# A change to a kernel

A Trainium2 kernel in raw Bass. Each change is traced through the code before it is run; then its result is given, and at the end why.

## The inputs

From the reference program:

~~~python
kernel_name = 'mk_gps_d1_gnn_r16_01db31'
~~~

The reference program's inputs, by name, type and shape:

~~~text
x: float32 [3125, 256]
src: int32 [53125]
dst: int32 [53125]
edge_weight: float32 [53125]
L0_gnn_W: float32 [256, 256]
L0_gnn_b: float32 [256]
L0_mix_Wq: float32 [256, 256]
L0_mix_Wk: float32 [256, 256]
L0_mix_Wv: float32 [256, 256]
L0_mix_Wm: float32 [256, 256]
L0_mix_W1: float32 [512, 512]
L0_mix_W2: float32 [512, 256]
L0_mix_g1: float32 [256]
L0_mix_b1: float32 [256]
L0_mix_g2: float32 [256]
L0_mix_b2: float32 [256]
L0_ffn_gate_w: float32 [256, 16]
L0_ffn_gate_b: float32 [16]
L0_ffn_w1: float32 [16, 256, 512]
L0_ffn_w2: float32 [16, 256, 512]
L0_ffn_w3: float32 [16, 512, 256]
~~~

## The kernel

This version passes the check below. Parts that the changes do not touch are left out, as marked.

~~~python
from contextlib import ExitStack
import concourse.bass as bass
from concourse import mybir
ALU = mybir.AluOpType
ACT = mybir.ActivationFunctionType
F32 = mybir.dt.float32
BF16 = mybir.dt.bfloat16
I32 = mybir.dt.int32
AX = mybir.AxisListType.X
DVE = (mybir.EngineType.DVE,)
PE = (mybir.EngineType.PE,)
SP = (mybir.EngineType.SP,)
P = 128
# ... lines 14 to 17 left out
def gps_layer(nc, x, src, dst, edge_weight, gnn_W, gnn_b, Wq, Wk, Wv, Wm, W1, W2, g1, b1, g2, b2,
              gate_w, gate_b, ew1, ew2, ew3, out):
    N, C = x.shape
# ... lines 21 to 25 left out
    NG = 13
    COLS = -(-E // P)
    GE = COLS // NG
    GT = GE
    LAST_ROW = E - (P - 1) * COLS
    BINS = NT
    CROSS = BINS - 1
    STEPS = GT + CROSS
    FIELDS = 3
# ... lines 35 to 42 stand in the diff
    RING = 4
    UNITS = GT // 2 + PAIRS
    HID = W1.shape[1]
    HC = HID // P
    NE = gate_w.shape[1]
    EH = ew1.shape[2]
    EHC = EH // P
    ETILES = (2 * N + NE * (P - 1)) // P
    HD = C // HEADS
# ... lines 52 to 58 stand in the diff
    with ExitStack() as ctx:
        def sb(name, shape, dt=F32):
            return ctx.enter_context(nc.sbuf_tensor(name, shape, dt))
        def sem(name):
            return ctx.enter_context(nc.semaphore(name))
        xnT = sb("xnT", [P, KC, NT * P])
        agg = sb("agg", [P, NT, C])
        arena = sb("arena", [P, 2 * GT * C])
        rows = [arena[:, h * GT * C:(h + 1) * GT * C].rearrange("p (t c) -> p t c", c=C) for h in range(2)]
        xn = arena[:, 0:NT * C].rearrange("p (t c) -> p t c", c=C)
        ident = sb("ident", [P, P])
        iota = sb("iota", [P, P])
        iota_all = sb("iota_all", [P, NT * P])
        before = sb("before", [P, P])
        after = sb("after", [P, P])
        ones = sb("ones", [P, P])
# ... lines 75 to 92 left out
        slots = sb("slots", [P, 2, NT], I32)
        slot_parts = sb("slot_parts", [P, 2, 2, NT], I32)
        token = sb("token", [P, NT, 2])
        token_tile = sb("token_tile", [P, ETILES])
        token_of = sb("token_of", [P, ETILES], I32)
        spare_row = sb("spare_row", [P, 1])
        gates = sb("gates", [P, 2, NT])
        owner = sb("owner", [1, ETILES], I32)
# ... lines 101 to 105 left out
        edge_i = sb("edge_i", [P, 2, COLS], I32)
        edge = sb("edge", [P, FIELDS, COLS])
        bin_f = edge_i[:, 1, :].bitcast(F32)
        in_bin = sb("in_bin", [P, BINS, GE])
        count = sb("count", [P, 1 + BINS * GE])
        in_tile = sb("in_tile", [P, CH, GT])
        record = [sb(f"record{k}", [P, CH, FIELDS, GT]) for k in range(2)]
        in_slot = [sb(f"in_slot{k}", [P, CH, P]) for k in range(2)]
        place_i = sb("place_i", [P, 3, GE], I32)
        place_f = sb("place_f", [P, GE])
# ... lines 116 to 130 stand in the diff
                at[0] = start
            a = arena[:, at[0]:at[0] + slots_ * width].rearrange("p (s c) -> p s c", c=width)
            at[0] += slots_ * width
            return a
        y_ring = ring(C, 2 * U, GT * C)
        k_neg = ring(C)
        keys_of = ring(C)
        assert at[0] <= 2 * GT * C
# ... lines 139 to 144 left out
        assert at[0] <= 2 * GT * C
# ... lines 146 to 156 left out
        assert e_end + NT * P <= 2 * GT * C
# ... lines 158 to 160 left out
        back_at = sb("back_at", [P, ETILES], I32)
# ... lines 162 to 169 left out
            for s in shape:
                n *= s
            a = arena[:, r_at[0]:r_at[0] + n]
            r_at[0] += n
            if len(shape) == 2:
                a = a.rearrange("p (a b) -> p a b", b=shape[1])
            return a if dt == F32 else a.bitcast(dt)
# ... lines 177 to 184 stand in the diff
        gnn_turned, gnnT_ready = sem("gnn_turned"), sem("gnnT_ready")
        xn_turned, xnT_kept, ky_made, y_kept, k_exp, k_ready = sem("xn_turned"), sem("xnT_kept"), sem("ky_made"), sem("y_kept"), sem("k_exp"), sem("k_ready")
# ... lines 187 to 193 stand in the diff
        ring_att, ring_msg, ring_msgT, ring_msgT_sb = sem("ring_att"), sem("ring_msg"), sem("ring_msgT"), sem("ring_msgT_sb")
        ring_mm, ring_n1, ring_n1T, ring_n1T_sb = sem("ring_mm"), sem("ring_n1"), sem("ring_n1T"), sem("ring_n1T_sb")
        ring_h, ring_h_sb, ring_h2, ring_h2_read = sem("ring_h"), sem("ring_h_sb"), sem("ring_h2"), sem("ring_h2_read")
        ring_x1 = sem("ring_x1")
        ring_n3, n3_stored, ring_n3T, ring_n3T_sb, ring_gate, logits_made = sem("ring_n3"), sem("n3_stored"), sem("ring_n3T"), sem("ring_n3T_sb"), sem("ring_gate"), sem("logits_made")
        ring_var = [sem(f"ring_var{n}") for n in range(3)]
        ring_std = [sem(f"ring_std{n}") for n in range(3)]
        logits_neg, exp_ready, choice_counts, choice_prefix, slots_ready = sem("logits_neg"), sem("exp_ready"), sem("choice_counts"), sem("choice_prefix"), sem("slots_ready")
        etiles_made, row_numbers, tile_numbers = sem("etiles_made"), sem("row_numbers"), sem("tile_numbers")
        places_made, tokens_summed, tokens_ready = sem("places_made"), sem("tokens_summed"), sem("tokens_ready")
        e_weights = [sem(f"e_weights{s}") for s in range(WS)]
        e_rows = [sem(f"e_rows{s}") for s in range(WS)]
        e_turned, e_feat, e_h1, e_h2, e_silu, e_hidden, e_out, e_out_sb = (
            sem("e_turned"), sem("e_feat"), sem("e_h1"), sem("e_h2"), sem("e_silu"), sem("e_hidden"), sem("e_out"), sem("e_out_sb"))
        e_added = sem("e_added")
        x1_stored, gates_made, gates_summed, gates_ready, out_written = sem("x1_stored"), sem("gates_made"), sem("gates_summed"), sem("gates_ready"), sem("out_written")
# ... lines 210 to 213 left out
        def tile_of(a, i, j):
            return a[:].rearrange("p (a b) c -> p a b c", b=U)[:, bass.ds(i, 1), j, :].rearrange("p a c -> p (a c)")
        def xnT_of(k, i, j):
            return xnT[:, k, :].rearrange("p (a b c) -> p a b c", b=U, c=P)[:, bass.ds(i, 1), j, :].rearrange("p a c -> p (a c)")
        def edges_of(a, g, k=None):
            first = g * GE + (0 if k is None else k * CH)
            return a[:, first:first + (GE if k is None else CH)]
        count_begin = count[:, 0:BINS * GE].rearrange("p (b c) -> p b c", c=GE)[:, :, 0]
        count_end = count[:, 1:1 + BINS * GE].rearrange("p (b c) -> p b c", c=GE)[:, :, GE - 1]
        x_tiles = x[0:(NT - 1) * P, :].rearrange("(t p) c -> p t c", p=P)
        def evictions(g, unit):
            return g * EVICTS + (2 * unit + 2 if unit < GT // 2 else GT + unit - GT // 2 + 1)
        def evictions_before(g, unit):
            return evictions(g, unit - RING) if unit >= RING else evictions(g - 1, unit - RING + UNITS)
        def bank_of(g, unit):
            return bank[(g * UNITS + unit) % RING]
        block = ctx.enter_context(nc.Block())
        @block.sync
        def _(sp):
# ... lines 233 to 250 left out
            for a, b in ((bias_row[:, 0, :], b2), (bias_row[:, 1, :], gnn_b)):
                sp.dma_start(a, b.rearrange("(a c) -> a c", a=1).to_broadcast([P, C])).then_inc(biases_loaded, 16)
            loads = [(wq[:, :, :], Wq.rearrange(chunks, p=P)), (wm[:, :, :], Wm.rearrange(chunks, p=P)),
                     (w1[:, :, :], W1.rearrange(chunks, p=P)),
                     (w2[:, :, :], W2.rearrange(chunks, p=P)), (gw[:, :, :], gate_w.rearrange(chunks, p=P)),
                     (g2r[:, :], g2.rearrange("(a c) -> a c", a=1).to_broadcast([P, C])),
                     (gate_row[:, :], gate_b.rearrange("(a c) -> a c", a=1).to_broadcast([P, NE]))]
# ... lines 258 to 288 left out
            def e_owner(q, s):
                return nc.values_load(owner[0:1, :].rearrange("p (a b) -> p a b", b=WS)[:, bass.ds(q, 1), s], engines=SP,
                                   min_val=0, max_val=NE - 1,
                                   skip_runtime_bounds_check_because="it is a minimum with NE - 1 of a count")
            def e_load_weights(e, s, kinds):
                for w, b, k in kinds:
                    sp.dma_start(w[s].rearrange("p (k n) -> p k n", k=k),
                                 b.rearrange("e (k p) n -> e p k n", p=P)[bass.ds(e, 1), :, :, :].rearrange("e p k n -> (e p) k n"))\
# ... lines 297 to 324 left out
        def _(act):
# ... lines 326 to 331 left out
                act.wait_ge(var_ready, i + 1)
                act.activation(x_root[:, 0, own], x_stat[:, own, 7], ACT.Sqrt, bias=epsc[:, 0:1]).then_inc(std_ready, 1)
            def slot_hot(g, k):
                act.wait_ge(places_ready, g + 1)
                if g * CHUNKS + k >= 2:
                    act.wait_ge(reordered, g * CHUNKS + k - 1)
                for c in range(CH):
# ... lines 339 to 344 stand in the diff
                    act.wait_ge(xn_turned, t + 1)
                    act.activation(xnT[:, :, t * P:(t + 1) * P], bank[j][:, 0:C].rearrange("p (k c) -> p k c", k=KC), ACT.Copy)\
                        .then_inc(xnT_kept, 1)
            x_roots(0)
            x_roots(1)
            act.wait_ge(gnn_turned, 1)
            act.activation(wky[:, :, C:2 * C], bank[6][:, :].rearrange("p (k n) -> p k n", k=KC), ACT.Copy).then_inc(gnnT_ready, 1)
            keep_turned(0)
            x_roots(2)
            slot_hot(0, 0)
            slot_hot(0, 1)
            x_roots(3)
            slot_hot(0, 2)
            x_roots(4)
            slot_hot(0, 3)
            for i in range(TURNS):
                for j in range(U):
                    t = i * U + j
                    act.wait_ge(ky_made, t + 1)
                    if i >= 1:
                        act.wait_ge(k_ready, t - U + 1)
                    act.activation(k_neg[:, j, :], bank[j][:, 0:C], ACT.Relu, scale=-1.0)
                    if i >= 2 and j == 0:
                        act.wait_ge(y_stored[i % 2], 16 * (i // 2))
# ... lines 369 to 383 stand in the diff
                act.wait_ge(ring_qneg, ready(i * U + j))
                act.nop(nofuse=True)
                act.activation(neg[:, j, :], neg[:, j, :], ACT.Exp).then_inc(ring_qexp, 1)
            def copy_out(i, j, produced, b, to, done):
                act.wait_ge(produced, ready(i * U + j))
                act.nop(nofuse=True)
                act.activation(to, bank[b][:, 0:C], ACT.Copy).then_inc(done, 1)
# ... lines 391 to 396 left out
            def n1_turned(i, j):
                act.wait_ge(ring_n1T, ready(i * U + j))
                act.nop(nofuse=True)
                for k in range(KC):
                    last = act.activation(feat[:, j, k * P:(k + 1) * P], bank[j][:, k * P:(k + 1) * P], ACT.Identity,
                                          scale=g1c[:, k:k + 1], bias=b1c[:, k:k + 1])
# ... lines 403 to 407 left out
            def dense(i, past):
# ... lines 409 to 418 left out
                for j in range(U):
# ... lines 420 to 422 left out
                    if past is not None:
# ... lines 424 to 439 left out
            for c in range(2):
                act.wait_ge(etiles_made, c + 1)
                act.activation(numbered[:, c, :, 0, :], in_etile[:, c, :, :], ACT.Copy, scale=token[:, 0, 0:1]).then_inc(row_numbers, 1)
# ... lines 443 to 451 left out
        def _(pool):
# ... lines 453 to 455 left out
            pool.memset(agg[:, NT - 1, :], 0.0)
            pool.drain().then_inc(zero_pad, 1)
            pool.memset(epsc[:, :], LN_EPS)
            pool.memset(ones[:, :], 1.0)
            pool.memset(ident[:, :], 0.0)
            pool.memset(before[:, :], 1.0)
            pool.memset(after[:, :], 1.0)
# ... lines 463 to 471 stand in the diff
            pool.affine_select(out=before[:, :], in_=before[:, :], compare_op=ALU.is_gt, fill=0.0, base=0,
                               pattern=[[1, P]], channel_multiplier=-1)
            pool.affine_select(out=after[:, :], in_=after[:, :], compare_op=ALU.is_gt, fill=0.0, base=0,
                               pattern=[[-1, P]], channel_multiplier=1)
# ... lines 476 to 481 stand in the diff
            pool.iota(token[:, :, 0], [[0, NT]], base=0, channel_multiplier=1, allow_small_or_imprecise_dtypes=True)
            pool.iota(token[:, :, 1], [[1, NT]], base=1, channel_multiplier=0, allow_small_or_imprecise_dtypes=True)
            pool.iota(spare_row[:, :], [[0, 1]], base=N + P, channel_multiplier=1, allow_small_or_imprecise_dtypes=True)
            pool.wait_ge(biases_loaded, 32)
            pool.tensor_tensor(bias_row[:, 0, :], bias_row[:, 0, :], bias_row[:, 1, :], ALU.add)
            for i in range(TURNS):
                own = slice(i * U, (i + 1) * U)
                pool.wait_ge(xn_ready, i + 1)
                pool.tensor_tensor(agg[:, own, :], agg[:, own, :], xn[:, own, :], ALU.add)
                pool.drain()
                pool.tensor_tensor(agg[:, own, :], agg[:, own, :], bias_row[:, 0, :].unsqueeze(1).to_broadcast([P, U, C]), ALU.add)
            pool.drain().then_inc(base_ready, 1)
            def gather(g):
                h = g % 2
                pool.wait_ge(list_ready, g + 1)
                if g >= 2:
                    pool.wait_ge(met, (g - 1) * STEPS)
                for t in range(GT):
                    pool.indirect_dma_start(rows[h][:, t, :], None, y_rows,
                                            bass.IndirectOffsetOnAxis(ap=gather_i[h][:, t:t + 1], axis=0)).then_inc(gathered[h][t // GC], 16)
# ... lines 502 to 504 left out
            for g in range(NG):
                gather(g)
            for c in range(2):
                pool.wait_ge(etiles_made, c + 1)
                pool.tensor_tensor(numbered[:, c, :, 1, :], in_etile[:, c, :, :],
                                   token[:, :, 1].unsqueeze(2).to_broadcast([P, NT, ETILES]), ALU.mult).then_inc(tile_numbers, 1)
            def e_gather(n):
                pool.indirect_dma_start(e_x[:, n % WS, :], None, n3_rows, bass.IndirectOffsetOnAxis(ap=token_of[:, n:n + 1], axis=0))\
                    .then_inc(e_rows[n % WS], 16)
            def e_add(n):
# ... lines 515 to 517 left out
                pool.indirect_dma_start(sum_rows, bass.IndirectOffsetOnAxis(ap=back_at[:, n:n + 1], axis=0), e_y[:, n % 2, :], None,
                                        compute_op=ALU.add).then_inc(e_added, 16)
# ... lines 520 to 531 left out
        def _(pe):
# ... lines 533 to 536 left out
            def turn(j, a, b=None):
                for k in range(KC):
                    last = pe.transpose(bank[j if b is None else b][:, k * P:(k + 1) * P], a[:, j, k * P:(k + 1) * P], ident[:, :])
                return last
            def project(j, w, n):
                for k in range(KC):
                    last = pe.matmul(bank[j][:, 0:n], feat[:, j, k * P:(k + 1) * P], w[:, k, 0:n],
                                     start=(k == 0), stop=(k == KC - 1))
                return last
            pe.wait_ge(consts_ready, 1)
# ... lines 547 to 556 stand in the diff
                pe.wait_ge(slot_hot_ready, g * CHUNKS + k + 1)
                if k == 0:
                    pe.matmul(bins_of_tiles, ones[0:BINS, :], meets[:, :], start=True, stop=True)
                for c in range(CH):
# ... lines 561 to 566 stand in the diff
                    t = i * U + j
                    if i >= 1:
                        pe.wait_ge(k_ready, t - U + 1)
                        pe.wait_ge(y_kept, t - U + 1)
                    for k in range(KC):
                        last = pe.transpose(bank[j][:, k * P:(k + 1) * P], xn[:, t, k * P:(k + 1) * P], ident[:, :])
                    last.then_inc(xn_turned, 1)
            def project_ky(i):
# ... lines 575 to 580 left out
            def sum_xk(i):
                for j in range(U):
# ... lines 583 to 588 left out
                    for m in range(KC):
                        last = pe.matmul(bank[6][:, m:m + 1], keys_of[0:tokens, j, m * P:(m + 1) * P], ones[0:tokens, 0:1],
# ... lines 591 to 594 left out
            for m in range(KC):
                for k in range(KC):
                    last = pe.transpose(bank[6][:, k * C + m * P:k * C + (m + 1) * P], gnn_raw[:, m, k * P:(k + 1) * P], ident[:, :])
            last.then_inc(gnn_turned, 1)
            turn_xn(0)
            pe.wait_ge(gnnT_ready, 1)
            for i in range(TURNS):
                project_ky(i)
                if i == 0:
# ... lines 604 to 609 stand in the diff
                sum_xk(i)
                if i >= 1:
                    reorder(1, i - 1)
            pe.wait_ge(xk_ready, 1)
            for m in range(KC):
                for k in range(KC):
                    last = pe.matmul(bank[6][:, (m + 1) * P:(m + 2) * P], XK[:, k, m * P:(m + 1) * P], wv[:, k, m * P:(m + 1) * P],
                                     start=(k == 0), stop=(k == KC - 1))
            last.then_inc(kv_made, 1)
            def add_up(g):
                h = g % 2
                pe.wait_ge(list_ready, g + 1)
# ... lines 622 to 634 stand in the diff
                _, row_of = nc.values_load_multi_w_load_instructions(
                    cross_row[h][0:1, :], engines=PE, min_val=0, max_val=GT - 1,
                    skip_runtime_bounds_check_because="tiles are clipped when the list is made")
# ... lines 638 to 647 stand in the diff
                        reorder(g + 2, (b + 6) // 8)
            for g in range(NG):
                add_up(g)
            pe.wait_ge(weights_loaded, 16 * 11)
            pe.wait_ge(evicted, NG * EVICTS)
            pe.wait_ge(kvd_ready, 1)
            def query(i, j):
# ... lines 655 to 708 left out
            def dense(i, past):
                for j in range(U):
                    query(i, j)
                if past is not None:
# ... lines 713 to 721 left out
                for j in range(U):
# ... lines 723 to 725 left out
                    if past is not None:
# ... lines 727 to 739 left out
            pe.matmul(bank[7][:, 32:32 + NE], ones[:, :], tiny[:, 0, 0:NE], start=True, stop=True).then_inc(choice_prefix, 1)
# ... lines 741 to 757 left out
            def e_turn(n, q, s):
# ... lines 759 to 762 left out
                for k in range(KC):
                    last = pe.transpose(bank[4 + h][:, k * P:(k + 1) * P], e_x[:, s, k * P:(k + 1) * P], ident[:, :])
# ... lines 765 to 802 left out
        def _(dve):
# ... lines 804 to 816 left out
            def x_norm(i):
# ... lines 818 to 821 left out
                for t in range(i * U, (i + 1) * U):
                    last = dve.tensor_scalar(xn[:, t, :], agg[:, t, :], x_stat[:, t, 6:7], x_root[:, 1, t:t + 1],
                                             ALU.subtract, ALU.mult)
                last.then_inc(xn_ready, 1)
            def count_bins(g):
                dve.tensor_tensor(in_bin[:, :, :], edges_of(bin_f, g).unsqueeze(1).to_broadcast([P, BINS, GE]),
                                  iota[:, 0:BINS].unsqueeze(2).to_broadcast([P, BINS, GE]), ALU.is_equal)
                dve.drain()
                flat = in_bin[:, :, :].rearrange("p b c -> p (b c)")
                dve.tensor_tensor_scan(count[:, 1:1 + BINS * GE], flat, flat, 0.0, ALU.add, ALU.max).then_inc(counts_ready, 1)
            def find_places(g):
                dve.wait_ge(prefix_ready, g + 1)
                places = count[:, 1:1 + BINS * GE].rearrange("p (b c) -> p b c", c=GE)
                dve.scalar_tensor_tensor(places, cross_before.unsqueeze(2).to_broadcast([P, BINS, GE]), -1.0, places,
                                         ALU.add, ALU.add)
                dve.tensor_copy(ends[:, :], ends_col)
                dve.drain()
                dve.tensor_tensor(places, places, in_bin[:, :, :], ALU.mult)
                dve.tensor_scalar(meets[:, :], tile_start[:, :], ends[:, 0:1], None, ALU.is_ge)
                dve.drain()
                with nc.allow_low_precision(reason="each sum is one whole number and zeros"):
                    dve.tensor_reduce(place_i[:, 0, :], places.rearrange("p b c -> p c b"), AX, ALU.add)
# ... lines 844 to 847 left out
                dve.tensor_scalar(place_f[:, :], place_i[:, 2, :], -1.0, None, ALU.mult).then_inc(places_ready, 1)
            def make_records(g, k):
                own = slice(k * CH, (k + 1) * CH)
                dve.drain()
                dve.tensor_tensor(in_tile[:, :, :], place_i[:, 1, own].unsqueeze(2).to_broadcast([P, CH, GT]),
                                  iota[:, 0:GT].unsqueeze(1).to_broadcast([P, CH, GT]), ALU.is_equal)
                dve.drain()
                if g * CHUNKS + k >= 2:
                    dve.wait_ge(reordered, g * CHUNKS + k - 1)
                for f in range(FIELDS):
                    last = dve.tensor_tensor(record[k % 2][:, :, f, :], in_tile[:, :, :],
                                             edges_of(edge[:, f, :], g, k).unsqueeze(2).to_broadcast([P, CH, GT]), ALU.mult)
                last.then_inc(record_ready, 1)
            def make_list(g):
                h = g % 2
                field = [in_order[:, f * GT:(f + 1) * GT] for f in range(FIELDS)]
                dve.wait_ge(reordered, (g + 1) * CHUNKS)
                dve.drain()
                dve.tensor_copy(gather_i[h][:, :], field[1])
                dve.tensor_copy(node[h][:, 0:GT], field[0])
                dve.tensor_copy(weight[h][:, 0:GT], field[2])
# ... lines 869 to 883 stand in the diff
                    dve.wait_ge(k_exp, t + 1)
                    if i >= 1:
                        dve.wait_ge(xk_added, t - U + 1)
                    dve.scalar_tensor_tensor(keys_of[:, j, :], bank[j][:, 0:C], 0.0, k_neg[:, j, :], ALU.max, ALU.add).then_inc(k_ready, 1)
            x_stats(0)
            dve.wait_ge(edges_loaded, 96)
            dve.tensor_copy(edge[:, 0, :], edge_i[:, 0, :])
# ... lines 891 to 906 left out
            x_norm(2)
            make_records(0, 2)
            x_stats(4)
            x_norm(3)
            make_records(0, 3)
            x_norm(4)
            keys(0)
# ... lines 914 to 919 stand in the diff
            make_records(1, 1)
            make_records(1, 2)
            keys(3)
# ... lines 923 to 936 stand in the diff
                dve.wait_ge(evicted, g * EVICTS + t)
                dve.tensor_tensor(own, bank_of(g, t // 2)[:, (t % 2) * C:(t % 2 + 1) * C], own, ALU.add).then_inc(evicted, 1)
            def evict_pair(g, a):
                own = agg[:, 2 * a + 1:2 * a + 3, :].rearrange("p t c -> p (t c)")
                dve.wait_ge(met, g * STEPS + GT + 2 * a + 2)
                dve.wait_ge(evicted, g * EVICTS + GT + a)
                dve.tensor_tensor(own, bank_of(g, GT // 2 + a), own, ALU.add).then_inc(evicted, 1)
# ... lines 944 to 979 stand in the diff
                    make_list(g + 2)
            dve.wait_ge(base_ready, 1)
            for g in range(NG):
                add_up(g)
                if g == 0:
                    dve.wait_ge(kv_made, 1)
                    for m in range(KC):
                        dve.tensor_scalar(KV[:, m, 0:P], bank[6][:, (m + 1) * P:(m + 2) * P], 1.0 / N, None, ALU.mult)
# ... lines 988 to 995 left out
            def queries(i):
                for j in range(U + 2):
# ... lines 998 to 1001 left out
                    if j >= 2:
# ... lines 1003 to 1005 left out
                        dve.scalar_tensor_tensor(wide[:, t, 0:C], bank[t][:, 0:C], 0.0, neg[:, t, :], ALU.max, ALU.add).then_inc(ring_qelu, 1)
            def messages(i):
                for j in range(U + 2):
                    if j >= 2:
                        t = j - 2
                        both = bank[t][:, 0:KC * (P + HPC)].rearrange("p (m c) -> p m c", m=KC)
                        for m in range(KC):
                            last = dve.scalar_tensor_tensor(
                                tok[:, t, m * P:(m + 1) * P].rearrange("p (a d) -> p a d", a=HPC),
                                both[:, m, 0:P].rearrange("p (a d) -> p a d", a=HPC), float(N),
                                tiny[:, 1, (t % 2) * KC * HPC + m * HPC:(t % 2) * KC * HPC + (m + 1) * HPC].unsqueeze(2)
                                .to_broadcast([P, HPC, HD]), ALU.mult, ALU.mult)
# ... lines 1018 to 1022 left out
                    if j < U:
# ... lines 1024 to 1027 left out
                        dve.tensor_scalar(z, both[:, :, P:P + HPC], ATT_EPS, None, ALU.add)
                    dve.drain()
            def layer_norm(n, i, produced, source, result):
                for j in range(U + 2):
                    if j < U:
                        if produced is not None:
# ... lines 1034 to 1046 left out
            def plain(n, source, to, done, wait=None):
                def result(j):
                    t = j - 1
                    if 0 <= t < U:
                        if wait is not None:
                            wait(t)
                        dve.tensor_scalar(to[:, t, :], source(t), stat[:, n, t, 6:7], stat[:, n, t, 9:10], ALU.subtract, ALU.mult)\
                            .then_inc(done, 1)
                return result
            def residual(i):
                def result(j):
                    if 1 <= j < U + 1:
                        t = j - 1
                        dve.scalar_tensor_tensor(tok[:, t, :], bank[t][:, 0:C], stat[:, 1, t, 6:7], g2r[:, :], ALU.subtract, ALU.mult)\
                            .then_inc(ring_h2_read, 1)
                    if j >= 2:
                        t = j - 2
                        dve.scalar_tensor_tensor(tile_of(agg, i, t), tok[:, t, :], stat[:, 1, t, 9:10], tile_of(agg, i, t), ALU.mult, ALU.add)\
                            .then_inc(ring_x1, 1)
                return result
            def last_norm_and_gate(i):
# ... lines 1068 to 1075 left out
                dve.tensor_tensor(logits[:, :, :].rearrange("p (a b) e -> p a b e", b=U)[:, bass.ds(i, 1), :, :]
                                  .rearrange("p a b e -> p (a b) e"),
                                  bank[7][:, 0:U * NE].rearrange("p (b e) -> p b e", b=U),
                                  gate_row[:, :].unsqueeze(1).to_broadcast([P, U, NE]), ALU.add).then_inc(logits_made, 1)
            def dense(i, past):
# ... lines 1081 to 1084 left out
                if past is not None:
# ... lines 1086 to 1097 left out
            iota_e = iota[:, 0:NE].unsqueeze(1).to_broadcast([P, NT, NE])
            def wide_of(a):
                return a.unsqueeze(2).to_broadcast([P, NT, NE])
# ... lines 1101 to 1104 left out
            dve.tensor_reduce(total, logits[:, :, :], AX, ALU.add)
# ... lines 1106 to 1108 left out
            dve.tensor_tensor(logits[:, :, :], logits[:, :, :], wide_of(total), ALU.mult)
            dve.drain()
            for c, chosen in ((0, hot1), (1, hot2)):
# ... lines 1112 to 1115 left out
                dve.scalar_tensor_tensor(cand, cand, float(NE), iota_e, ALU.mult, ALU.add)
# ... lines 1117 to 1119 left out
                dve.tensor_tensor(chosen, iota_e, wide_of(pick), ALU.is_equal)
                dve.drain()
                if c == 0:
                    dve.scalar_tensor_tensor(logits[:, :, :], hot1, -2.0, logits[:, :, :], ALU.mult, ALU.add)
                    dve.drain()
            dve.tensor_tensor(total, gates[:, 0, :], gates[:, 1, :], ALU.add)
# ... lines 1126 to 1128 left out
            for c in range(2):
                dve.tensor_tensor(gates[:, c, :], gates[:, c, :], total, ALU.mult)
# ... lines 1131 to 1141 left out
            dve.tensor_tensor(cand, hot1, hot2, ALU.add)
            dve.drain()
            dve.tensor_tensor(taken, cand.rearrange(by_expert), valid[:, :].unsqueeze(1).to_broadcast([P, NE, NT]), ALU.mult)
# ... lines 1145 to 1147 left out
            dve.tensor_tensor_scan(run[:, 1:1 + NE * NT], flat, flat, 0.0, ALU.add, ALU.max)
# ... lines 1149 to 1153 left out
            tiles_i = routing(NE, dt=I32)
            dve.tensor_scalar(tiles_i, bank[7][:, 32:32 + NE], float(P - 1), None, ALU.add)
# ... lines 1156 to 1160 left out
            dve.tensor_tensor_scan(tiny[:, 2, 0:NE], tiny[:, 1, 0:NE], tiny[:, 1, 0:NE], 0.0, ALU.add, ALU.max)
# ... lines 1162 to 1164 left out
            dve.scalar_tensor_tensor(tiny[:, 3, 0:NE], tiny[:, 3, 0:NE], float(P), begin, ALU.mult, ALU.subtract)
            dve.drain()
            dve.tensor_tensor(tiny[:, 3, 0:NE], bank[7][:, 0:NE], tiny[:, 3, 0:NE], ALU.add)
            dve.drain()
            spot = run[:, 0:NE * NT].rearrange("p (e t) -> p e t", t=NT)
            dve.tensor_tensor(spot, spot, tiny[:, 3, 0:NE].unsqueeze(2).to_broadcast([P, NE, NT]), ALU.add)
            dve.drain()
            for c, chosen in ((0, hot1), (1, hot2)):
                dve.tensor_tensor(taken, spot, chosen.rearrange(by_expert), ALU.mult)
                dve.drain()
                dve.tensor_reduce(first, taken.rearrange("p e t -> p t e"), AX, ALU.add)
# ... lines 1176 to 1179 left out
            dve.tensor_tensor(over[0:1], tiny[0:1, 2, 0:NE].unsqueeze(1).to_broadcast([1, ETILES, NE]),
                              iota[0:1, 0:ETILES].unsqueeze(2).to_broadcast([1, ETILES, NE]), ALU.is_le)
            dve.drain()
            last_of = routing(ETILES)
            dve.tensor_reduce(last_of[0:1], over[0:1], AX, ALU.add)
            dve.drain()
            dve.tensor_scalar(last_of[0:1], last_of[0:1], float(NE - 1), None, ALU.min)
# ... lines 1187 to 1192 left out
            for part, to, n, done in ((1, in_etile, ETILES, etiles_made), (0, in_place, P, places_made)):
                for c in range(2):
                    dve.tensor_tensor(to[:, c, :, :], slot_parts[:, part, c, :].unsqueeze(2).to_broadcast([P, NT, n]),
                                      iota[:, 0:n].unsqueeze(1).to_broadcast([P, NT, n]), ALU.is_equal).then_inc(done, 1)
            def gated_slots(c):
                for n in range(3):
                    dve.tensor_tensor(gated[:, c, :, n, :], in_etile[:, c, :, :],
                                      gate_piece[:, c, n, :].unsqueeze(2).to_broadcast([P, NT, ETILES]), ALU.mult).then_inc(gates_made, 1)
# ... lines 1201 to 1204 left out
            dve.tensor_scalar(token_tile[:, :], bank[6][:, ETILES:2 * ETILES], -1.0, None, ALU.add)
            dve.drain()
            dve.scalar_tensor_tensor(token_tile[:, :], token_tile[:, :], float(P), bank[6][:, 0:ETILES], ALU.mult, ALU.add)
# ... lines 1208 to 1213 left out
            dve.scalar_tensor_tensor(back_at[:, :], unused[:, :], spare_row[:, 0:1], token_tile[:, :], ALU.mult, ALU.add)
# ... lines 1215 to 1217 left out
            for n in (1, 0):
                dve.drain()
                dve.tensor_tensor(slot_gate[:, :], summed[:, n, :], slot_gate[:, :], ALU.add)
# ... lines 1221 to 1226 left out
            def e_gated(n, h):
# ... lines 1228 to 1231 left out
                dve.tensor_tensor(e_hid[:, h, :], bank[2 + h][:, :], e_act[:, h, :], ALU.mult).then_inc(e_hidden, 1)
            def e_result(n, n_half, h):
                dve.wait_ge(e_out, n + 3)
                if n_half is not None:
                    dve.wait_ge(e_added, 32 * n_half + 16 * h - 16)
                dve.nop(nofuse=True)
                gate_of = (slot_gate[:, n:n + 1] if isinstance(n, int) else
                           slot_gate[:, :].rearrange("p (a b) -> p a b", b=2)[:, bass.ds(n_half, 1), h])
                dve.tensor_scalar(e_y[:, h, :], bank[6 + h][:, 0:C], gate_of, None, ALU.mult).then_inc(e_out_sb, 1)
# ... lines 1241 to 1276 left out
~~~

## The check

Each version is built for the chip and then run in the instruction-level simulator with its race detector on. The run must end, and the outputs must be finite and agree with the reference within bounds. A version can fail by a data race, a semaphore race, a deadlock, NaN or inf, wrong values, a read of memory that it has not written, or a refusal by the build. The simulator fills memory that was never written with NaN and refuses most reads of bytes that still belong to an earlier tile.

## Change 1, to the kernel above

~~~diff
--- before.py
+++ after.py
@@ -35,8 +35,9 @@
     CH = 8
     CHUNKS = GE // CH
     GC = 4
-    HOTS = 8
-    LEAD = 4
+    HB = 8
+    ROW_BATCHES = GT // HB
+    BATCHES = STEPS // HB
     MLOAD = 16
     PAIRS = CROSS // 2
     EVICTS = GT + PAIRS
@@ -52,7 +53,7 @@
     HPC = P // HD
     WS = 4
     assert NT == U * TURNS and GE * NG == COLS and 0 < LAST_ROW <= COLS and ETILES % WS == 0
-    assert GE % CH == 0 and GT % GC == 0 and GT % MLOAD == 0 and CROSS % 2 == 0 and CROSS <= 32
+    assert GE % CH == 0 and GT % GC == 0 and GT % HB == 0 and CROSS % HB == 0 and GT % MLOAD == 0 and CROSS % 2 == 0 and CROSS <= 32
     y_rows = nc.dram_tensor("y_rows", [N, C], F32).ap()
     n3_rows = nc.dram_tensor("n3_rows", [N, C], F32).ap()
     sum_rows = nc.dram_tensor("sum_rows", [N + P, C], F32).ap()
@@ -116,15 +117,18 @@
         ends = sb("ends", [BINS, 1])
         tile_start = sb("tile_start", [BINS, GT])
         meets = sb("meets", [BINS, GT])
-        start_i = sb("start_i", [1, 3, CROSS], I32)
+        start_i = sb("start_i", [GT, 4, CROSS], I32)
+        tile_no = sb("tile_no", [GT, 1])
+        nodeT = sb("nodeT", [GT, P])
+        met_first = sb("met_first", [GT, CROSS])
+        cross_node = [sb(f"cross_node{h}", [P, CROSS]) for h in range(2)]
         bin_of = [sb(f"bin_of{h}", [1, GT], I32) for h in range(2)]
         cross_row = [sb(f"cross_row{h}", [1, CROSS], I32) for h in range(2)]
-        cross_col = [sb(f"cross_col{h}", [1, CROSS], I32) for h in range(2)]
         gather_i = [sb(f"gather_i{h}", [P, GT], I32) for h in range(2)]
-        node = [sb(f"node{h}", [P, GT + 1]) for h in range(2)]
-        weight = [sb(f"weight{h}", [P, GT + 1]) for h in range(2)]
+        node = [sb(f"node{h}", [P, GT]) for h in range(2)]
+        weight = [sb(f"weight{h}", [P, GT]) for h in range(2)]
         node_in_bin = [sb(f"node_in_bin{h}", [P, GT]) for h in range(2)]
-        hot = sb("hot", [P, HOTS, P])
+        hot = sb("hot", [P, 2, HB, P])
         at = [0]
         def ring(width, slots_=U, start=None):
             if start is not None:
@@ -177,8 +181,9 @@
         psum = ctx.enter_context(nc.psum_tensor("psum", [P, 8 * 512], F32))
         bank = [psum[:, i * 512:(i + 1) * 512] for i in range(8)]
         cross_before, ends_col, ends_row, bins_of_tiles, in_order = (
-            bank[7][:, 0:BINS], bank[7][0:BINS, 32:33], bank[7][0:1, 40:40 + BINS], bank[7][:, 72:72 + GT],
+            bank[7][:, 0:BINS], bank[7][0:BINS, 32:33], bank[7][0:GT, 40:40 + BINS], bank[7][:, 72:72 + GT],
             bank[7][:, 128:128 + FIELDS * GT])
+        turned_nodes, picked_nodes = bank[7][0:GT, 256:256 + P], bank[7][:, 384:384 + CROSS]
         edges_padded, edges_loaded, weights_loaded, first_weights, zero_pad = sem("edges_padded"), sem("edges_loaded"), sem("weights_loaded"), sem("first_weights"), sem("zero_pad")
         consts_ready, var_ready, std_ready, xn_ready, y_stored = sem("consts_ready"), sem("var_ready"), sem("std_ready"), sem("xn_ready"), [sem(f"y_stored{h}") for h in range(2)]
         x_loaded = [sem(f"x_loaded{i}") for i in range(TURNS)]
@@ -187,7 +192,9 @@
         xk_added, xk_ready, kv_made, kvd_ready = sem("xk_added"), sem("xk_ready"), sem("kv_made"), sem("kvd_ready")
         base_ready, biases_loaded = sem("base_ready"), sem("biases_loaded")
         counts_ready, prefix_ready, record_ready, reordered, list_ready = sem("counts_ready"), sem("prefix_ready"), sem("record_ready"), sem("reordered"), sem("list_ready")
-        hot_ready, met, evicted = sem("hot_ready"), sem("met"), sem("evicted")
+        hot_ready, met, evicted, rows_scaled = sem("hot_ready"), sem("met"), sem("evicted"), sem("rows_scaled")
+        nodes_kept, nodes_turned, nodeT_kept, nodes_picked, picks_kept = (
+            sem("nodes_kept"), sem("nodes_turned"), sem("nodeT_kept"), sem("nodes_picked"), sem("picks_kept"))
         gathered = [[sem(f"gathered{h}_{q}") for q in range(GT // GC)] for h in range(2)]
         places_ready, slot_hot_ready = sem("places_ready"), sem("slot_hot_ready")
         ring_q, ring_qneg, ring_qexp, ring_qelu = sem("ring_q"), sem("ring_qneg"), sem("ring_qexp"), sem("ring_qelu")
@@ -339,6 +346,15 @@
                     act.activation(in_slot[k % 2][:, c, :], iota[:, :], ACT.Abs, bias=place_f[:, k * CH + c:k * CH + c + 1])
                 act.drain()
                 act.activation(in_slot[k % 2][:, :, :], in_slot[k % 2][:, :, :], ACT.Relu, scale=-1.0, bias=1.0).then_inc(slot_hot_ready, 1)
+            def scale_rows(g, q):
+                h = g % 2
+                act.wait_ge(gathered[h][q], 16 * GC * (g // 2 + 1))
+                for t in range(q * GC, (q + 1) * GC):
+                    last = act.activation(rows[h][:, t, :], rows[h][:, t, :], ACT.Copy, scale=weight[h][:, t:t + 1])
+                last.then_inc(rows_scaled, 1)
+            def keep_nodes(g):
+                act.wait_ge(nodes_turned, g + 1)
+                act.activation(nodeT[:, :], turned_nodes, ACT.Copy).then_inc(nodeT_kept, 1)
             def keep_turned(i):
                 for j in range(U):
                     t = i * U + j
@@ -369,15 +385,23 @@
                     act.activation(y_ring[:, (i % 2) * U + j, :], bank[j][:, C:2 * C], ACT.Copy).then_inc(y_kept, 1)
                     act.drain()
                     act.activation(k_neg[:, j, :], k_neg[:, j, :], ACT.Exp, scale=-1.0).then_inc(k_exp, 1)
+                if i == 1:
+                    keep_nodes(0)
                 if i + 1 < TURNS:
                     keep_turned(i + 1)
                 if i >= 1:
                     slot_hot(1, i - 1)
             act.wait_ge(xk_added, NT)
             act.activation(XK[:, :, :], bank[5][:, :].rearrange("p (k c) -> p k c", k=KC), ACT.Copy).then_inc(xk_ready, 1)
-            for g in range(2, NG):
-                for k in range(CHUNKS):
-                    slot_hot(g, k)
+            for q in range(GT // GC):
+                scale_rows(0, q)
+            for g in range(NG - 1):
+                scale_rows(g + 1, 0)
+                keep_nodes(g + 1)
+                for q in range(1, GT // GC):
+                    scale_rows(g + 1, q)
+                    if g + 2 < NG and q in (2, 3, 4, 6):
+                        slot_hot(g + 2, (2, 3, 4, 6).index(q))
             act.wait_ge(weights_loaded, 16 * 11)
             act.wait_ge(evicted, NG * EVICTS)
             def q_exp(i, j):
@@ -463,9 +487,6 @@
             pool.memset(valid[:, :], 1.0)
             pool.memset(KVd[:, :, :], 0.0)
             pool.memset(count[:, 0:1], 0.0)
-            for h in range(2):
-                pool.memset(node[h][:, GT:GT + 1], 0.0)
-                pool.memset(weight[h][:, GT:GT + 1], 0.0)
             pool.drain()
             pool.affine_select(out=ident[:, :], in_=ident[:, :], compare_op=ALU.not_equal, fill=1.0, base=0,
                                pattern=[[-1, P]], channel_multiplier=1)
@@ -476,6 +497,7 @@
             pool.affine_select(out=valid[:, NT - 1:NT], in_=valid[:, NT - 1:NT], compare_op=ALU.is_gt, fill=0.0, base=LAST,
                                pattern=[[0, 1]], channel_multiplier=-1)
             pool.iota(iota[:, :], [[1, P]], base=0, channel_multiplier=0, allow_small_or_imprecise_dtypes=True)
+            pool.iota(tile_no[:, :], [[0, 1]], base=0, channel_multiplier=1, allow_small_or_imprecise_dtypes=True)
             pool.iota(tile_start[:, :], [[P, GT]], base=0, channel_multiplier=0, allow_small_or_imprecise_dtypes=True)
             pool.drain().then_inc(consts_ready, 1)
             pool.iota(iota_all[:, :], [[1, NT * P]], base=0, channel_multiplier=0, allow_small_or_imprecise_dtypes=True)
@@ -547,10 +569,10 @@
             def prefix(g):
                 pe.wait_ge(counts_ready, g + 1)
                 if g >= 1:
-                    pe.wait_ge(list_ready, g)
+                    pe.wait_ge(picks_kept, g)
                 pe.matmul(cross_before, before[:, :], count_end, start=True, stop=False)
                 pe.matmul(cross_before, after[:, :], count_begin, start=False, stop=True)
-                pe.matmul(ends_row, ones[:, 0:1], count_end, start=True, stop=True)
+                pe.matmul(ends_row, ones[:, 0:GT], count_end, start=True, stop=True)
                 pe.matmul(ends_col, count_end, ones[:, 0:1], start=True, stop=True).then_inc(prefix_ready, 1)
             def reorder(g, k):
                 pe.wait_ge(record_ready, g * CHUNKS + k + 1)
@@ -561,6 +583,13 @@
                     last = pe.matmul(in_order, in_slot[k % 2][:, c, :], record[k % 2][:, c, :, :].rearrange("p f t -> p (f t)"),
                                      start=(k == 0 and c == 0), stop=(k == CHUNKS - 1 and c == CH - 1))
                 last.then_inc(reordered, 1)
+            def turn_nodes(g):
+                pe.wait_ge(nodes_kept, g + 1)
+                pe.transpose(turned_nodes, node[g % 2][:, :], ident[:, :]).then_inc(nodes_turned, 1)
+            def pick_nodes(g):
+                pe.wait_ge(nodeT_kept, g + 1)
+                pe.wait_ge(list_ready, g + 1)
+                pe.matmul(picked_nodes, nodeT[:, :], met_first[:, :], start=True, stop=True).then_inc(nodes_picked, 1)
             def turn_xn(i):
                 pe.wait_ge(xn_ready, i + 1)
                 for j in range(U):
@@ -604,6 +633,8 @@
                     for k in range(CHUNKS):
                         reorder(0, k)
                 if i == 1:
+                    turn_nodes(0)
+                    pick_nodes(0)
                     prefix(1)
                 if i + 1 < TURNS:
                     turn_xn(i + 1)
@@ -622,13 +653,18 @@
                 for t in range(GT):
                     n = g * STEPS + t
                     if t % GC == 0:
-                        pe.wait_ge(gathered[h][t // GC], 16 * GC * (g // 2 + 1))
-                    pe.wait_ge(hot_ready, n + 1)
+                        pe.wait_ge(rows_scaled, (g * GT + t) // GC + 1)
+                    if t % HB == 0:
+                        pe.wait_ge(hot_ready, n // HB + 1)
                     if t % 2 == 0 and g * UNITS + t // 2 >= RING:
                         pe.wait_ge(evicted, evictions_before(g, t // 2))
-                    pe.matmul(bank_of(g, t // 2)[:, (t % 2) * C:(t % 2 + 1) * C], hot[:, n % HOTS, :], rows[h][:, t, :],
+                    pe.matmul(bank_of(g, t // 2)[:, (t % 2) * C:(t % 2 + 1) * C], hot[:, n // HB % 2, n % HB, :], rows[h][:, t, :],
                               start=True, stop=True).then_inc(met, 1)
-                    if g + 2 < NG and t == 12:
+                    if g + 1 < NG and t == 6:
+                        turn_nodes(g + 1)
+                    if g + 1 < NG and t == 9:
+                        pick_nodes(g + 1)
+                    if g + 2 < NG and t == 14:
                         prefix(g + 2)
                     if g + 2 < NG and t == 28:
                         reorder(g + 2, 0)
@@ -638,10 +674,11 @@
                 for b in range(CROSS):
                     n = g * STEPS + GT + b
                     unit = GT // 2 + b // 2
-                    pe.wait_ge(hot_ready, n + 1)
+                    if n % HB == 0:
+                        pe.wait_ge(hot_ready, n // HB + 1)
                     if b % 2 == 0:
                         pe.wait_ge(evicted, evictions_before(g, unit))
-                    pe.matmul(bank_of(g, unit)[:, (b % 2) * C:(b % 2 + 1) * C], hot[:, n % HOTS, :],
+                    pe.matmul(bank_of(g, unit)[:, (b % 2) * C:(b % 2 + 1) * C], hot[:, n // HB % 2, n % HB, :],
                               rows[h][:, bass.ds(row_of[b], 1), :].rearrange("p t c -> p (t c)"),
                               start=True, stop=True).then_inc(met, 1)
                     if g + 2 < NG and b in (2, 10, 18):
@@ -869,15 +906,21 @@
                 dve.tensor_copy(bin_of[h][:, :], bins_of_tiles[0:1, :])
                 dve.tensor_copy(start_i[:, 0, :], ends_row[:, 0:CROSS])
                 dve.drain()
-                dve.scalar_tensor_tensor(node_in_bin[h][:, :], bins_of_tiles, -float(P), node[h][:, 0:GT], ALU.mult, ALU.add)
+                dve.scalar_tensor_tensor(node_in_bin[h][:, :], bins_of_tiles, -float(P), node[h][:, 0:GT], ALU.mult, ALU.add)\
+                    .then_inc(nodes_kept, 1)
                 dve.tensor_scalar(start_i[:, 1, :], start_i[:, 0, :], 7, None, ALU.arith_shift_right)
                 dve.tensor_scalar(start_i[:, 2, :], start_i[:, 0, :], P - 1, None, ALU.bitwise_and)
                 dve.drain()
                 dve.tensor_scalar(start_i[:, 2, :], start_i[:, 2, :], 0.0, float(GT), ALU.is_equal, ALU.mult)
-                dve.tensor_scalar(cross_row[h][:, :], start_i[:, 1, :], float(GT - 1), None, ALU.min)
-                dve.drain()
-                dve.tensor_tensor(cross_col[h][:, :], start_i[:, 1, :], start_i[:, 2, :], ALU.max)
+                dve.tensor_scalar(cross_row[h][:, :], start_i[0:1, 1, :], float(GT - 1), None, ALU.min)
+                dve.drain()
+                dve.tensor_tensor(start_i[:, 3, :], start_i[:, 1, :], start_i[:, 2, :], ALU.max)
+                dve.drain()
+                dve.tensor_scalar(met_first[:, :], start_i[:, 3, :], tile_no[:, 0:1], None, ALU.is_equal)
                 dve.drain().then_inc(list_ready, 1)
+            def keep_picked(g):
+                dve.wait_ge(nodes_picked, g + 1)
+                dve.tensor_copy(cross_node[g % 2][:, :], picked_nodes).then_inc(picks_kept, 1)
             def keys(i):
                 for j in range(U):
                     t = i * U + j
@@ -914,6 +957,7 @@
             make_list(0)
             count_bins(1)
             keys(1)
+            keep_picked(0)
             find_places(1)
             make_records(1, 0)
             keys(2)
@@ -923,14 +967,21 @@
             make_records(1, 3)
             keys(4)
             make_list(1)
-            def hot_row(g, t):
-                n = g * STEPS + t
-                dve.tensor_scalar(hot[:, n % HOTS, :], iota[:, :], node_in_bin[g % 2][:, t:t + 1], weight[g % 2][:, t:t + 1],
-                                  ALU.is_equal, ALU.mult).then_inc(hot_ready, 1)
-            def hot_cross(g, b, col):
-                n = g * STEPS + GT + b
-                dve.tensor_scalar(hot[:, n % HOTS, :], iota_all[:, (b + 1) * P:(b + 2) * P], node[g % 2][:, bass.ds(col, 1)],
-                                  weight[g % 2][:, bass.ds(col, 1)], ALU.is_equal, ALU.mult).then_inc(hot_ready, 1)
+            def hot_batch(g, j):
+                to = hot[:, (g * BATCHES + j) % 2, :, :]
+                if j < ROW_BATCHES:
+                    made = dve.tensor_tensor(to, node_in_bin[g % 2][:, j * HB:(j + 1) * HB].unsqueeze(2).to_broadcast([P, HB, P]),
+                                             iota[:, :].unsqueeze(1).to_broadcast([P, HB, P]), ALU.is_equal)
+                else:
+                    b = (j - ROW_BATCHES) * HB
+                    made = dve.tensor_tensor(to, cross_node[g % 2][:, b:b + HB].unsqueeze(2).to_broadcast([P, HB, P]),
+                                             iota_all[:, (b + 1) * P:(b + 1 + HB) * P].rearrange("p (b c) -> p b c", c=P), ALU.is_equal)
+                made.then_inc(hot_ready, 1)
+            def next_batch(g, j):
+                if j < BATCHES:
+                    hot_batch(g, j)
+                elif g + 1 < NG:
+                    hot_batch(g + 1, j - BATCHES)
             def evict_row(g, t, its_bin):
                 own = agg[:, bass.ds(its_bin, 1), :].rearrange("p t c -> p (t c)")
                 dve.wait_ge(met, g * STEPS + (t | 1) + 1)
@@ -944,36 +995,30 @@
             def add_up(g):
                 h = g % 2
                 if g == 0:
-                    for t in range(LEAD):
-                        hot_row(g, t)
+                    hot_batch(0, 0)
+                    hot_batch(0, 1)
                 for t in range(GT):
                     if t % MLOAD == 0:
                         _, its_bin = nc.values_load_multi_w_load_instructions(
                             bin_of[h][0:1, t:t + MLOAD], engines=DVE, min_val=0, max_val=BINS - 1,
                             skip_runtime_bounds_check_because="a tile's first edge lies in a bin")
-                    if t == GT - LEAD:
-                        _, col_of = nc.values_load_multi_w_load_instructions(
-                            cross_col[h][0:1, :], engines=DVE, min_val=0, max_val=GT,
-                            skip_runtime_bounds_check_because="tiles are clipped when the list is made")
-                    if t + LEAD < GT:
-                        hot_row(g, t + LEAD)
-                    else:
-                        hot_cross(g, t + LEAD - GT, col_of[t + LEAD - GT])
                     evict_row(g, t, its_bin[t % MLOAD])
+                    if t % HB == HB - 1:
+                        next_batch(g, t // HB + 2)
+                    if g + 1 < NG and t == 10:
+                        keep_picked(g + 1)
                     if g + 2 < NG:
                         if t == 2:
                             count_bins(g + 2)
-                        if t == 16:
+                        if t == 17:
                             find_places(g + 2)
                         if t in (22, 26):
                             make_records(g + 2, (t - 22) // 4)
                 for b in range(CROSS):
-                    if b + LEAD < CROSS:
-                        hot_cross(g, b + LEAD, col_of[b + LEAD])
-                    elif g + 1 < NG:
-                        hot_row(g + 1, b + LEAD - CROSS)
                     if b % 2 == 1:
                         evict_pair(g, b // 2)
+                    if b % HB == HB - 1:
+                        next_batch(g, ROW_BATCHES + b // HB + 2)
                     if g + 2 < NG and b in (3, 11):
                         make_records(g + 2, 2 + b // 8)
                 if g + 2 < NG:
~~~

### Trace

1. The diff, hunk by hunk.
 - Constants: HOTS and LEAD go; HB=8, ROW_BATCHES and BATCHES arrive, with two new divisibility asserts.
 - SBUF: `start_i` widens to [GT,4,CROSS]. `tile_no`, `nodeT`, `met_first` and `cross_node` are new. `cross_col` and the extra column of `node`/`weight` go. `hot` becomes [P,2,8,P].
 - Bank 7: `ends_row` covers GT partitions; `turned_nodes` is at 256..384 and `picked_nodes` at 384...
 - Semaphores: `rows_scaled`, `nodes_kept`, `nodes_turned`, `nodeT_kept`, `nodes_picked`, `picks_kept`.
 - ACT: `scale_rows` and `keep_nodes`; `slot_hot(g+2,..)` is interleaved with scaling.
 - Pool: memsets of the dropped columns go; an iota of `tile_no` is added.
 - PE: `prefix` waits on `picks_kept`; `turn_nodes` and `pick_nodes` are added; `add_up` waits per batch.
 - DVE: `make_list` builds `met_first`; `keep_picked`, `hot_batch` and `next_batch` are new; `find_places` moves to t=17.

2. Sizes. CH=8 and `make_records(0, 3)` as the last chunk give CHUNKS=4, so GE=GT=32. Five turns, with banks 5 and 6 kept apart from bank[j], and CROSS even with b reaching 18, fit U=5, NT=25, CROSS=24. Then STEPS=56, ROW_BATCHES=4, BATCHES=7, UNITS=28, EVICTS=44. The new asserts hold: 32%8=0 and 24%8=0.

3. SBUF growth per partition: hot +4096, start_i +96, tile_no 4, nodeT 512, met_first 96, cross_node 192, cross_col −192, node/weight −16, which is 4788 bytes. Many allocations are left out, so the total cannot be formed. This remains a small open risk.

4. Bank 7 columns: 0..25, 32, 40..65, 72..104, 128..224, 256..384, 384..408. They are disjoint and below 512. Operands: `ones[:, 0:GT]` as stationary gives 32 output partitions by 25. The transpose takes [128,32] to [32,128]. The pick has K=32, M=128, N=24. All are legal, fp32, and start at partition 0.

5. Can a new `start=True` clear an open accumulation? The Trainium skill's PSUM page says a first matmul clears the bits of the whole bank in the quadrants it writes. The long group in bank 7 is `in_order`, open from reorder(g+2,0) at t=28 to reorder(g+2,3) at b=18. In add_up(g), the turn at t=6, the pick at t=9 and the prefix at t=14 all precede it. In the early phase turn_nodes(0), pick_nodes(0) and prefix(1) at i=1 follow reorder(0,3) and precede reorder(1,0). The group is never interrupted.

6. Do two engines meet in bank 7? `nodes_kept` rides on the `node_in_bin` instruction, the last PSUM read of `make_list`; earlier reads were drained. PE then transposes. ACT reads after `nodes_turned`. PE picks after `nodeT_kept`, carried by that ACT read. DVE reads after `nodes_picked`. `prefix(g+2)` waits `picks_kept` ≥ g+2, which is keep_picked(g+1). The chain is serial. `find_places` at t=17 reads after `prefix_ready`, and the next PE access, at t=28, waits for records and slot masks made after those places.

7. `make_list` values. Ends are copied to 32 partitions; row 1 is start>>7 and row 2 is 32 when the start is aligned; after a drain row 3 is their maximum, and after another drain `met_first` compares it with `tile_no`. Partition t is 1 where tile t holds the crossing. An aligned start, or one at or beyond tile 32, gives a column of zeros, so the picked node is 0. `iota_all[:, (b+1)*P...]` starts at 128, so 0 matches nothing. This replaces the zero column in `node`/`weight`. `tile_no` is written before `consts_ready`; DVE's own wait for it lies in left-out lines, but `iota`, drained with it, is already used by `count_bins` earlier.

8. Weights. The old mask carried the weight; now `scale_rows` multiplies the gathered row once, and both the row matmul and the crossing matmul read the scaled row. A zero-weight slot has a zero row, so its 1 in `hot` adds nothing. Copy with a [P,1] scale is a form ACT already uses for `numbered`.

9. Is `weight` ordered for ACT? DVE `list_ready` goes to Pool's wait, to the DMA, to `gathered`, to ACT's wait of 64*(g//2+1), which needs all four DMAs of that `q`. Overwriting `weight[h]` in make_list(g+2) follows evict_pair(g,11), which waits met ≥ 56g+56; PE passed `rows_scaled` up to 8g+8 before that. Pool's regather waits for the same matmuls. Closed in both directions.

10. `hot` slots. Batch 2 is written at t=7 into slot 0 of g=0, after evict_row waited met ≥ 8, so batch 0 is consumed. Batches 3, 4 and 5 come at t=15, 23, 31, after met ≥ 16, 24, 32. At b=7, met ≥ 40 frees batch 4's slot for batch 6. At b=15 and 23, met ≥ 48 and 56 free slots for batches 0 and 1 of g+1. Slot parity is (7g+j)%2 for both engines, because n//8 = 7g+t//8. PE's wait n//8+1 matches the increment order. The last slice of `iota_all` ends at 25*128=3200, its size.

11. Reuse of the small tiles. `met_first` is rewritten by make_list(g+2) after keep_picked(g+1), hence after its pick. `nodeT` is rewritten after the next transpose, which follows the previous pick in PE order; the tensor page states that matmuls complete in program order. `node[h]` is rewritten two lists later, after its transpose was consumed. `cross_node` is written at t=10 and read from t=23 of the next group. For g=12 no list lies between, but DVE waits on its own later `evicted` increments, and the PSUM page calls its queue strict FIFO.

12. Early deadlock? PE at i=1 waits nodes_kept 1 from make_list(0), fed by reorder(0,0..3) at i=0. It then waits ACT's keep_nodes(0), which follows ky_made 10 (project_ky(1), issued before) and k_ready 5 (keys(0)). prefix(1) waits keep_picked(0), after keys(1); those need k_exp 10, which ACT gives before keep_nodes(0), and xk_added 5, from sum_xk(0) at i=0. ACT's keep_turned(2) follows PE's turn_xn(2), after prefix(1). No cycle appears.

13. Main-loop deadlock? In add_up(g), rows of g are already being scaled without a wait on that group. ACT's scale_rows(g+1,0) needs gather(g+1): list_ready g+2 and met ≥ 56g, both past. keep_nodes(g+1) needs t=6. PE at t=9 needs it. DVE at t=10 needs met 12, which comes after the pick. PE at t=14 needs evicted 8 (t=7) and keep_picked, both before. DVE at t=17 has prefix. slot_hot k=0,1 need only the earlier group's reorders and these places. k=2 waits reorder(g+2,0) at t=28, which needs records from t=22 and slot k=0. k=3 waits reorder(g+2,1) at b=2, needing k=1. PE at b=10 and 18 needs slots 2 and 3, with records from b=3 and 11. Scaling q=5..7 of g+1 waits only for DMAs. At g=11 and 12 the guards drop the matching producers and waits together. Closed.

14. Forecast: the riskiest new access is ACT's in-place scaling between the gather and two later PE reads; `pe.wait_ge(rows_scaled, (g * GT + t) // GC + 1)` and Pool's `met` wait close it. All added waits have one producer and consistent counts. What is left is the SBUF total, which cannot be formed. The version is expected to pass.

Verdict before the run: it passes the check (chance of passing: 84 in 100).

### Result

The version passed the check. It also gave the right result on a Trainium2 chip.

## Why change 1 passed

A near version deadlocked:

~~~text
DeadlockException: Deadlock detected!
simulate(): machine quiescent with 14 timeline(s) still parked — deadlock:
  Core 0: ACT waits for PE, PE waits for ACT.
  The program has branches, so an instruction said to be still to come may never run.
  Core 0: ACT is stuck at I-399 (Activation, kernel.py:362): xn_turned (Sem118) is 10 and must be >= 11. PE I-4042 (Matmult, kernel.py:601) would add 1, but comes 9 instructions after I-4030, where PE is stuck; 14 more instructions would add to it.
  Core 0: PE is stuck at I-4030 (EventSemaphore
~~~

From that version to this one:

~~~diff
--- before.py
+++ after.py
@@ -386,8 +386,8 @@
                     act.drain()
                     act.activation(k_neg[:, j, :], k_neg[:, j, :], ACT.Exp, scale=-1.0).then_inc(k_exp, 1)
+                if i == 1:
+                    keep_nodes(0)
                 if i + 1 < TURNS:
                     keep_turned(i + 1)
-                if i == 1:
-                    keep_nodes(0)
                 if i >= 1:
                     slot_hot(1, i - 1)
~~~

The easiest place to break was the order of ACT and PE at turn `i == 1`. PE issues `turn_nodes(0)`, `pick_nodes(0)` and `prefix(1)` before `turn_xn(2)`. `pick_nodes(0)` holds PE at `pe.wait_ge(nodeT_kept, g + 1)`, which only ACT's `keep_nodes(0)` raises. ACT's `keep_turned(2)` starts with `act.wait_ge(xn_turned, t + 1)` at t = 10, which only `turn_xn(2)` can meet.

The passing version places `if i == 1: keep_nodes(0)` ahead of `keep_turned(i + 1)`, so ACT releases PE before waiting for it. The near version has the same lines the other way round. Its message shows ACT stuck at I-399 with `xn_turned` at 10, needing 11, while PE is stuck at I-4030, with the transpose I-4042 still behind it. The printed PE line is cut off. Its wait is likely the `nodeT_kept` one, since the message says PE waits for ACT.

The rule comes from the code and the message: a wait that stands ahead of the increment its own partner needs, on one in-order queue, closes a cycle when the partner can meet that wait only after it has that increment. The Trainium skill states that ScalarE's queue is strict FIFO, so `keep_nodes(0)` cannot pass the blocked `keep_turned(2)`.

The trace in hindsight. Step 12 decided it: it walked turn 1 through PE, ACT and DVE, with `keep_nodes(0)` reached before `keep_turned(2)`, and found no cycle. The near run confirms that this order carries the weight. The pass settles the open SBUF total of step 3 (4788 bytes of growth, which recounts correctly): the build accepted it. Step 7 rested on DVE's own wait for `consts_ready`, in left-out lines, and step 2 inferred the sizes; the message's 10 + 1 + 14 = 25 `xn_turned` increments agrees with NT = 25. The chip result was right as well.

To carry over. When a change adds a two-way handshake between PE and ACT inside an existing turn loop, list both queues in issue order and check that each increment stands ahead of any wait that depends on what its partner issues later.
